# A change to a kernel

A Trainium2 kernel in Tile for eight cores. Each change is traced through the code before it is run; then its result is given, and at the end why.

## The inputs

From the reference program:

~~~python
kernel_name = 'mk_seq_postln_d1_jaxref_r4_98ecc4'
~~~

The reference program's inputs, by name, type and shape, before any split over the cores:

~~~text
L0_attn_hidden: bfloat16 [8, 512, 512]
L0_attn_time_decay: bfloat16 [512]
L0_attn_time_first: bfloat16 [512]
L0_attn_time_mix_key: bfloat16 [1, 1, 512]
L0_attn_time_mix_value: bfloat16 [1, 1, 512]
L0_attn_time_mix_receptance: bfloat16 [1, 1, 512]
L0_attn_Wk: bfloat16 [512, 512]
L0_attn_Wv: bfloat16 [512, 512]
L0_attn_Wr: bfloat16 [512, 512]
L0_attn_Wo: bfloat16 [512, 512]
L0_ffn_router_w: bfloat16 [8, 512]
L0_ffn_down_w: bfloat16 [8, 16, 512]
L0_ffn_up_w: bfloat16 [8, 512, 16]
~~~

## The kernel

This version passes the check below. Parts that the changes do not touch are left out, as marked.

~~~python
import heapq
import random
from concourse import mybir, bass
from concourse.libnrt import PhysicalAddress, get_dma_mask_from_physical, logical_to_physical_core_id
from concourse.masks import make_identity
A = mybir.AluOpType
AF = mybir.ActivationFunctionType
F32 = mybir.dt.float32
BF = mybir.dt.bfloat16
ET = mybir.EngineType
T = 512
H = 512
NC = 4
TC = 128
NT = T // TC
NEG = -1.0e38
RHO_MAX = 22.0
R_MAX = 20.0
S_MAX = 40.0
EPS = 1e-5
BANKS = 7
ROUNDS = 600
FILL = [13.6 + 0.3 * n for n in range(8)] + [46.0 + 0.8 * n for n in range(18)]
def input_shard_spec():
    return {"L0_attn_hidden": (("core_a", "core_b", "hbm"), None, None)}
class Op:
    __slots__ = ("engs", "reads", "writes", "fn", "preds", "succs", "prio", "n", "bank", "boost")
class Plan:
    LAT = 0.15
    PENALTY = {"V": 0.6}
    def __init__(self, arrivals):
        self.ops = []
        self.arrivals = arrivals
        self.group = ""
    def op(self, engs, reads, writes, fn, bank=None):
        o = Op()
        o.engs, o.reads, o.writes, o.fn, o.bank, o.boost = engs, list(reads), list(writes), fn, bank, self.group
        o.n = len(self.ops)
        self.ops.append(o)
    def link(self):
        ops = self.ops
        self.users = users = {}
        last_w, readers = {}, {}
        for o in ops:
            o.preds, o.succs = set(), set()
            for r in o.reads:
# ... lines 47 to 49 left out
            for w in o.writes:
                if w in last_w:
                    o.preds.add(last_w[w])
                for p in readers.get(w, []):
                    if p is not o:
                        o.preds.add(p)
                last_w[w] = o
                readers[w] = []
# ... lines 58 to 60 left out
            for p in o.preds:
                p.succs.add(o)
        for o in reversed(ops):
            o.prio = min(o.engs.values()) + max([s.prio + self.LAT for s in o.succs], default=0.0)
    def order(self, key):
        ops, users = self.ops, self.users
        free, busy = BANKS, {}
        left = {}
        for o in ops:
            if o.bank:
                left[o.bank] = len(users[o.bank])
        done, start = {}, {}
        npred = {o.n: len(o.preds) for o in ops}
        ready_at = {}
        for o in ops:
            if not o.preds:
                ready_at[o.n] = max([self.arrivals.get(r, 0.0) for r in o.reads], default=0.0)
        eng_free = {}
        pend = set(ready_at)
        events = [0.0]
        released = []
        seq = []
        t = 0.0
        while pend or len(seq) < len(ops):
# ... lines 85 to 93 left out
            while again:
                again = False
                cand = sorted((n for n in pend if ready_at[n] <= t + 1e-9), key=lambda n: (-key[n], n))
                for n in cand:
                    o = ops[n]
                    if o.bank and o.bank not in busy and free <= 0:
                        continue
                    best = min(o.engs, key=lambda e: max(eng_free.get(e, 0.0), t) + o.engs[e] + self.PENALTY.get(e, 0.0))
                    if eng_free.get(best, 0.0) > t + 1e-9:
                        continue
                    c = o.engs[best]
                    if o.bank and o.bank not in busy:
                        busy[o.bank] = True
                        free -= 1
                    eng_free[best] = t + c
                    seq.append((t, n, best))
                    pend.discard(n)
                    heapq.heappush(events, t + c)
# ... lines 112 to 117 left out
                    for s in sorted(o.succs, key=lambda q: q.n):
                        npred[s.n] -= 1
                        ready_at[s.n] = max(ready_at.get(s.n, 0.0), t + c + self.LAT)
                        if npred[s.n] == 0:
                            a = max([self.arrivals.get(r, 0.0) for r in s.reads], default=0.0)
                            ready_at[s.n] = max(ready_at[s.n], a)
                            pend.add(s.n)
                            heapq.heappush(events, ready_at[s.n])
                    again = True
                    break
            for n in pend:
                if ready_at[n] > t:
                    heapq.heappush(events, ready_at[n])
        return t, seq
    def search(self, rounds):
        self.link()
        rng = random.Random(1)
        names = sorted({o.boost for o in self.ops})
        best = None
        cur = {g: 0.0 for g in names}
        noise = [0.0] * len(self.ops)
        for i in range(rounds):
            trial, tn = dict(cur), list(noise)
            if i:
                if rng.random() < 0.5:
                    g = rng.choice(names)
                    trial[g] += rng.gauss(0, 3.0)
                else:
                    for _ in range(rng.randint(1, 8)):
                        tn[rng.randrange(len(tn))] += rng.gauss(0, 3.0)
            end, seq = self.order([o.prio + trial[o.boost] + tn[o.n] for o in self.ops])
            if best is None or end <= best[0]:
                best = (end, seq)
                cur, noise = trial, tn
        return best
    def issue(self):
        for t, n, e in self.search(ROUNDS)[1]:
            if self.ops[n].fn is not None:
                self.ops[n].fn(e)
def kernel(tc, ins, outs):
    nc = tc.nc
    V, S, P, PE, SP = nc.vector, nc.scalar, nc.gpsimd, nc.tensor, nc.sync
    out = outs[0]
    x_d = ins["L0_attn_hidden"]
    S.preload_act_table_set("natural_log_exp_and_others")
    with (
        tc.sbuf_pool(name="const", bufs=1) as cp,
        tc.psum_pool(name="ps", bufs=1) as pp,
        nc.allow_low_precision(reason="bf16 intermediates"),
    ):
        sb = {}
        def st(name, shape, dt=BF):
            sb[name] = cp.tile(shape, dt, name=name)
            return sb[name]
        x = st("x", [128, NT, H])
        w = {nm: st(nm, [128, NC, H]) for nm in ("Wk", "Wv", "Wr", "Wo")}
        vec, vec2 = st("vec", [12, 128]), st("vec2", [8, 128])
        dwn, rwn, upn = st("dwn", [128, H]), st("rwn", [8, H]), st("upn", [128, NC, 8, 16])
        def rows(nm):
            ap = ins["L0_attn_" + nm]
            ap = ap[0, 0, :] if len(ap.shape) == 3 else ap[:]
            return ap.rearrange("(c p) -> c p", p=128)
        def loadw(nm, lo=0, hi=H):
            SP.dma_start(out=w[nm][:, :, lo:hi], in_=ins["L0_attn_" + nm].rearrange("(c p) f -> p c f", p=128)[:, :, lo:hi])
        SP.dma_start(out=x[:, 0, :], in_=x_d[0, 0:128, :])
        S.dma_start(out=vec[0:4, :], in_=rows("time_mix_key"))
        SP.dma_start(out=x[:, 1, :], in_=x_d[0, 128:256, :])
        loadw("Wk", 0, 256)
        S.dma_start(out=vec[4:8, :], in_=rows("time_mix_value"))
        S.dma_start(out=vec[8:12, :], in_=rows("time_mix_receptance"))
        S.dma_start(out=vec2[4:8, :], in_=rows("time_first"))
        SP.dma_start(out=vec2[0:4, :], in_=rows("time_decay"))
        loadw("Wk", 256, 512)
        loadw("Wv")
        loadw("Wr")
        for j in range(2, NT):
            SP.dma_start(out=x[:, j, :], in_=x_d[0, 128 * j:128 * j + 128, :])
        loadw("Wo")
        SP.dma_start(out=dwn[:], in_=ins["L0_ffn_down_w"].rearrange("e i h -> (e i) h"))
        SP.dma_start(out=rwn[:], in_=ins["L0_ffn_router_w"][:, :])
        for e in range(8):
            SP.dma_start(out=upn[:, :, e, :], in_=ins["L0_ffn_up_w"][e].rearrange("(c p) i -> p c i", p=128))
        arrivals = {"x0": 12.5, "x1": 12.6, "Wk0": 13.5, "Wk1": 14.3, "vec": 13.5, "vec2": 14.2, "Wv": 16.0, "Wr": 17.6, "x2": 18.0, "x3": 18.4,
                    "Wo": 20.0, "dwn": 20.5, "upn": 23.0}
        pl = Plan(arrivals)
        op = pl.op
        ident = st("ident", [128, 128])
        make_identity(nc, ident[:])
        zero = st("zero", [128, 512])
        V.memset(zero[:], 0.0)
        c20 = st("c20", [128, 1], F32)
        V.memset(c20[:], R_MAX)
        c22 = st("c22", [128, 1], F32)
        V.memset(c22[:], RHO_MAX)
        ceps = st("ceps", [128, 1], F32)
        V.memset(ceps[:], EPS)
        tdl = st("tdl", [128, 128])
        V.memset(tdl[:], 0.0)
        ones = st("ones", [128, 128])
        V.memset(ones[:], 1.0 / H)
        HT = st("HT", [128, NC, T + 1])
        HD, HK, HV, HR, Y = (st(nm, [128, NC, T]) for nm in ("HD", "HK", "HV", "HR", "Y"))
        MX, NU, DE = (st(nm, [128, NC, T + 1]) for nm in ("MX", "NU", "DE"))
# ... lines 221 to 225 left out
        P.tensor_scalar(out=nident[:], in0=ident[:], scalar1=-1.0, scalar2=0.0, op0=A.mult, op1=A.add)
        sel = st("sel", [128, NC, 256])
        P.tensor_tensor(out=sel[:], in0=ident[:, 0:4].unsqueeze(2).to_broadcast([128, NC, 256]),
                        in1=ident[:, 32:36].unsqueeze(2).to_broadcast([128, NC, 256]), op=A.add)
        EV = {"V": V, "P": P}
        bank = {}
        def ps(key, shape, dt):
            if key not in bank:
                bank[key] = pp.tile(shape, dt, name=key, tag="b", bufs=BANKS)
            return bank[key]
        def evac(e, out, in_, scale=1.0):
            if e == "S":
                S.activation(out=out, in_=in_, func=AF.Copy, scale=scale)
            elif scale == 1.0:
                V.tensor_copy(out=out, in_=in_)
            else:
                V.tensor_scalar(out=out, in0=in_, scalar1=scale, scalar2=None, op0=A.mult)
        pw = pp.tile([128, 512], F32, name="pw", tag="w", bufs=1)
        for n in range(8):
            PE.matmul(pw[:], lhsT=zero[:, 0:128], rhs=zero[:], start=True, stop=True)
        cv = st("cv", [128, 12], F32)
        td, tfc, tde, tp = st("td", [128, NC], F32), st("tfc", [128, NC], F32), st("tde", [4, 128], F32), st("tp", [128, NC], F32)
        op({"PE": 0.12}, ["vec"], ["pv"], lambda e: PE.transpose(ps("pv", [128, 12], BF)[:], vec[:], ident[0:12, 0:12]), bank="pv")
        op({"V": 0.08}, ["pv"], ["cv"], lambda e: V.tensor_copy(out=cv[:], in_=bank["pv"][:]))
        op({"PE": 0.12}, ["vec2"], ["pv2"], lambda e: PE.transpose(ps("pv2", [128, 8], BF)[:], vec2[:], ident[0:8, 0:8]), bank="pv2")
        op({"S": 0.06}, ["pv2"], ["tp"], lambda e: S.activation(out=tp[:], in_=bank["pv2"][:, 0:4], func=AF.Exp))
        op({"V": 0.07}, ["pv2"], ["tfc"], lambda e: V.tensor_copy(out=tfc[:], in_=bank["pv2"][:, 4:8]))
        op({"V": 0.07}, ["tp"], ["td"], lambda e: V.tensor_scalar(out=td[:], in0=tp[:], scalar1=-1.0, scalar2=None, op0=A.mult))
        op({"S": 0.2}, ["vec2"], ["tde"], lambda e: S.activation(out=tde[:], in_=vec2[0:4, :], func=AF.Exp))
        op({"V": 0.135}, ["tde"], ["tdl0"], lambda e: V.tensor_scalar(out=tdl[0:4, :], in0=tde[:], scalar1=-1.0, scalar2=None, op0=A.mult))
        op({"V": 0.2}, ["tde", "tdl0"], ["tdl"], lambda e: V.scalar_tensor_tensor(out=tdl[32:36, :], in0=tde[:], scalar=-1.0, in1=tdl[0:4, :], op0=A.mult, op1=A.subtract))
        def trans(j):
            def mm(e):
                t = ps(f"ph{j}", [128, NC, TC], BF)
                for c in range(NC):
                    PE.transpose(t[:, c, :], x[:, j, 128 * c:128 * c + 128], ident[:])
            op({"PE": 0.27}, [f"x{j}"], [f"ph{j}"], mm, bank=f"ph{j}")
            op({"S": 0.48, "V": 0.335}, [f"ph{j}"], [f"HT{j}"],
               lambda e: evac(e, HT[:, :, TC * j + 1:TC * j + 1 + TC], bank[f"ph{j}"][:]))
        def hts(t0, tn):
            return [f"HT{j}" for j in range(max(0, (t0 - 1) // TC), (t0 + tn - 1) // TC + 1)]
        def diff(t0, tn, eng):
            op({eng: tn * 4 * (0.00215 if eng == "P" else 0.0006)}, hts(t0, tn), [f"HD{t0}"],
               lambda e: EV[eng].tensor_tensor(out=HD[:, :, t0:t0 + tn], in0=HT[:, :, t0 + 1:t0 + 1 + tn], in1=HT[:, :, t0:t0 + tn], op=A.subtract))
        def mix(n, M, t0, tn, eng):
            for i in range(NC):
                def f(e, i=i):
                    o, d, m = M[:, i, t0:t0 + tn], HD[:, i, t0:t0 + tn], cv[:, 4 * n + i:4 * n + i + 1]
                    if e == "S":
                        S.activation(out=o, in_=d, func=AF.Copy, scale=m)
                    else:
                        EV[e].tensor_scalar(out=o, in0=d, scalar1=m, scalar2=1.0, op0=A.mult, op1=A.mult)
                op({"P": 0.23 + tn * 0.00085, "V": 0.14 if tn == 128 else 0.2, "S": 0.14 + tn * 0.00105}, [f"HD{t0}", "cv"], [f"M{n}{i}@{t0}"], f)
            op({"P": tn * 4 * 0.00215, "V": tn * 4 * 0.0006}, [f"M{n}{i}@{t0}" for i in range(NC)] + hts(t0, tn), [f"M{n}@{t0}"],
               lambda e: EV[e].tensor_tensor(out=M[:, :, t0:t0 + tn], in0=M[:, :, t0:t0 + tn], in1=HT[:, :, t0:t0 + tn], op=A.add))
        wak = st("wak", [128, NC, H])
        def prescale_k(h):
            for c in range(NC):
                def f(e, c=c):
                    o, i, m = wak[:, c, 256 * h:256 * h + 256], w["Wk"][:, c, 256 * h:256 * h + 256], cv[:, c:c + 1]
                    if e == "S":
                        S.activation(out=o, in_=i, func=AF.Copy, scale=m)
                    else:
                        EV[e].tensor_scalar(out=o, in0=i, scalar1=m, scalar2=1.0, op0=A.mult, op1=A.mult)
                op({"V": 0.2, "S": 0.4, "P": 0.45}, [f"Wk{h}", "cv"], [f"wak{h}{c}"], f)
        DR, UP, dr, dm = st("DR", [128, NC, 137]), st("UP", [128, H]), st("dr", [128, NC, 136]), st("dm", [128, 136])
        V.memset(DR[:, :, 136:137], -1.0 / H)
        def ffn_weights():
            pl.group = "ffn"
            def mm(e):
                pd = ps("pd", [128, NC, 136], BF)
                for c in range(NC):
                    PE.transpose(pd[:, c, 0:128], dwn[:, 128 * c:128 * c + 128], ident[:])
                    PE.transpose(pd[:, c, 128:136], rwn[:, 128 * c:128 * c + 128], ident[0:8, 0:8])
            op({"PE": 0.5}, ["dwn"], ["pd"], mm, bank="pd")
            def ev(e):
                evac(e, dr[:, :, 0:128], bank["pd"][:, :, 0:128], -1.0)
                evac(e, dr[:, :, 128:136], bank["pd"][:, :, 128:136])
            op({"S": 0.56, "V": 0.42}, ["pd"], ["dr"], ev)
            def mm2(e):
                pm = ps("pm", [128, 136], F32)
                for c in range(NC):
                    PE.matmul(pm[:], lhsT=ones[:], rhs=dr[:, c, :], start=(c == 0), stop=(c == NC - 1))
            op({"PE": 0.3}, ["dr"], ["pm"], mm2, bank="pm")
            op({"S": 0.2, "V": 0.2}, ["pm"], ["dm"], lambda e: evac(e, dm[:], bank["pm"][:]))
            op({"P": 1.17}, ["dr", "dm"], ["DR"], lambda e: P.tensor_tensor(out=DR[:, :, 0:136], in0=dr[:], in1=dm[:].unsqueeze(1).to_broadcast([128, NC, 136]), op=A.subtract))
            def mm3(e):
                pu = ps("pu", [128, NC, 128], BF)
                for c in range(NC):
                    PE.transpose(pu[:, c, :], upn[:, c, :, :].rearrange("p e i -> p (e i)"), ident[:])
            op({"PE": 0.27}, ["upn"], ["pu"], mm3, bank="pu")
            op({"S": 0.48, "V": 0.335}, ["pu"], ["UP"], lambda e: evac(e, UP[:], bank["pu"][:].rearrange("p c h -> p (c h)"), -1.0))
        class Piece:
            def __init__(self, nm, t0, tn, c0, nch, before, mt):
                self.nm, self.t0, self.tn, self.c0, self.nch, self.before, self.mt = nm, t0, tn, c0, nch, before, mt
                self.cs = range(c0, c0 + nch)
                self.size = nch * tn
            def cur(self, t):
                return t[:, self.c0:self.c0 + self.nch, self.t0 + 1:self.t0 + 1 + self.tn]
            def prv(self, t):
                return t[:, self.c0:self.c0 + self.nch, self.t0:self.t0 + self.tn]
            def tile(self, nm, dt=BF):
                return st(f"{nm}_{self.nm}", [128, self.nch, self.tn], dt)
            def bank(self, nm):
                return ps(f"{nm}_{self.nm}", [128, self.nch, self.tn], F32)
            def keys(self, nm):
                return [f"{nm}{c}_{self.nm}" for c in self.cs]
            def prevs(self, nm):
                return [f"{nm}{c}_{b.nm}" for b in self.before for c in b.cs if c in self.cs]
        def proj(q):
            k = "_" + q.nm
            pl.group = "proj" + q.nm
            r = q.size / 512
            mmc = q.tn * 0.000515
            wks = [f"Wk{h}" for h in range(2) if any(c // 2 == h for c in q.cs)]
            def mv(nm, M, W):
                def f(e):
                    b = q.bank(nm)
                    for n, o in enumerate(q.cs):
                        for i in range(NC):
                            PE.matmul(b[:, n, :], lhsT=w[W][:, i, 128 * o:128 * o + 128], rhs=M[:, i, q.t0:q.t0 + q.tn], start=(i == 0), stop=(i == NC - 1))
                return f
            if q.t0 == 0:
                h = q.c0 // 2
                def mk1(e):
                    b = q.bank("psk")
                    for n, o in enumerate(q.cs):
                        for i in range(NC):
                            PE.matmul(b[:, n, :], lhsT=w["Wk"][:, i, 128 * o:128 * o + 128], rhs=HT[:, i, 0:q.tn], start=(i == 0), stop=False)
                        for i in range(NC):
                            PE.matmul(b[:, n, :], lhsT=wak[:, i, 128 * o:128 * o + 128], rhs=HD[:, i, 0:q.tn], start=False, stop=(i == NC - 1))
                op({"PE": 8 * q.nch * mmc}, wks + hts(0, q.tn) + [f"wak{h}{c}" for c in range(NC)] + [f"HD{q.mt}"], ["psk" + k], mk1, bank="psk" + k)
            else:
                op({"PE": 4 * q.nch * mmc}, wks + [f"M0@{q.mt}"], ["psk" + k], mv("psk", HK, "Wk"), bank="psk" + k)
            q.kb = q.tile("kb")
            op({"S": 0.05 + 0.43 * r, "V": 0.06 + 0.54 * r}, ["psk" + k], ["kb" + k], lambda e: evac(e, q.kb[:], bank["psk" + k][:]))
            op({"PE": 4 * q.nch * mmc}, ["Wv", f"M1@{q.mt}"], ["psv" + k], mv("psv", HV, "Wv"), bank="psv" + k)
            q.vs = q.tile("vs")
            op({"S": 0.05 + 0.43 * r, "V": 0.06 + 0.54 * r}, ["psv" + k], ["vs" + k], lambda e: evac(e, q.vs[:], bank["psv" + k][:]))
            op({"PE": 4 * q.nch * mmc}, ["Wr", f"M2@{q.mt}"], ["psr" + k], mv("psr", HR, "Wr"), bank="psr" + k)
            q.rb, q.er = q.tile("rb", F32), q.tile("er")
            def rclamp(e):
                if e == "S":
                    S.activation(out=q.rb[:], in_=bank["psr" + k][:], func=AF.Relu, bias=c20[:])
                else:
                    V.tensor_scalar(out=q.rb[:], in0=bank["psr" + k][:], scalar1=R_MAX, scalar2=0.0, op0=A.add, op1=A.max)
            op({"S": 0.14 + 0.43 * r, "V": 0.06 + 0.54 * r}, ["psr" + k], ["rb" + k], rclamp)
            op({"S": 0.14 + 0.47 * r}, ["rb" + k], ["er" + k], lambda e: S.activation(out=q.er[:], in_=q.rb[:], func=AF.Exp, scale=-1.0, bias=c20[:]))
            op({"P": 0.1 + 0.48 * r, "V": 0.06 + 0.14 * r}, ["er" + k], ["eq" + k],
               lambda e: EV[e].tensor_scalar(out=q.er[:], in0=q.er[:], scalar1=1.0, scalar2=1.0, op0=A.mult, op1=A.add))
        def wkv(q):
            pl.group = "wkv" + q.nm
            k = "_" + q.nm
            t0, tn, r = q.t0, q.tn, q.size / 512
            sc = 0.11 + tn * 0.00208
            TT = {"V": 0.065 + 0.27 * r, "P": 0.08 + 1.03 * r}
            for n, c in enumerate(q.cs):
                op({"V": sc}, ["kb" + k, "td"] + [p for p in q.prevs("MX") if p.startswith(f"MX{c}_")], [f"MX{c}{k}"],
                   lambda e, n=n, c=c: V.tensor_tensor_scan(out=MX[:, c, t0 + 1:t0 + 1 + tn], data0=td[:, c:c + 1].to_broadcast([128, tn]), data1=q.kb[:, n, :],
                                                            initial=MX[:, c, t0:t0 + 1], op0=A.add, op1=A.max))
            al, be, ra, rho = q.tile("al", F32), q.tile("be"), q.tile("ra", F32), q.tile("rho")
            mxs = q.keys("MX")
            def ma(e):
                b = q.bank("psa")
                PE.matmul(b[:], lhsT=tdl[:], rhs=sel[:, q.c0:q.c0 + q.nch, 0:tn], start=True, stop=False)
                PE.matmul(b[:], lhsT=ident[:], rhs=q.prv(MX), start=False, stop=False)
                PE.matmul(b[:], lhsT=nident[:], rhs=q.cur(MX), start=False, stop=True)
            op({"PE": 0.79 * r}, mxs + ["tdl"], ["psa" + k], ma, bank="psa" + k)
            op({"S": 0.05 + 0.43 * r}, ["psa" + k], ["al" + k], lambda e: S.activation(out=al[:], in_=bank["psa" + k][:], func=AF.Exp))
            rbe = q.tile("rbe", F32)
            def mb(e):
                q.beta_in = rbe
                if e == "P":
                    P.tensor_tensor(out=rbe[:], in0=q.kb[:], in1=q.cur(MX), op=A.subtract)
                else:
                    q.beta_in = b = q.bank("psb")
                    PE.matmul(b[:], lhsT=ident[:], rhs=q.kb[:], start=True, stop=False)
                    PE.matmul(b[:], lhsT=nident[:], rhs=q.cur(MX), start=False, stop=True)
            op({"PE": 0.53 * r, "P": 0.08 + 1.03 * r}, mxs + ["kb" + k], ["psb" + k], mb, bank="psb" + k)
            op({"S": 0.05 + 0.43 * r}, ["psb" + k], ["be" + k], lambda e: S.activation(out=be[:], in_=q.beta_in[:], func=AF.Exp))
            op({"P": 0.08 + 1.03 * r}, ["kb" + k] + mxs, ["rd" + k], lambda e: P.tensor_tensor(out=ra[:], in0=q.kb[:], in1=q.prv(MX), op=A.subtract))
            for n, c in enumerate(q.cs):
                op({"V": 0.07 + tn * 0.00053}, ["rd" + k, "tfc"], [f"ra{n}" + k],
                   lambda e, n=n, c=c: V.tensor_scalar(out=ra[:, n, :], in0=ra[:, n, :], scalar1=tfc[:, c:c + 1], scalar2=RHO_MAX, op0=A.add, op1=A.min))
            op({"S": 0.05 + 0.47 * r}, [f"ra{n}" + k for n in range(q.nch)], ["rho" + k], lambda e: S.activation(out=rho[:], in_=ra[:], func=AF.Exp))
            for n, c in enumerate(q.cs):
                op({"V": sc}, ["al" + k, "be" + k] + [p for p in q.prevs("DE") if p.startswith(f"DE{c}_")], [f"DE{c}{k}"],
                   lambda e, n=n, c=c: V.tensor_tensor_scan(out=DE[:, c, t0 + 1:t0 + 1 + tn], data0=al[:, n, :], data1=be[:, n, :],
                                                            initial=DE[:, c, t0:t0 + 1], op0=A.mult, op1=A.add))
            bv, dn, rr, yn = q.tile("bv"), q.tile("dn"), q.tile("rr"), q.tile("yn")
            lg = q.rb
            op(TT, ["be" + k, "vs" + k], ["bv" + k], lambda e: EV[e].tensor_tensor(out=bv[:], in0=be[:], in1=q.vs[:], op=A.mult))
            op(TT, ["rho" + k] + q.keys("DE"), ["dn" + k], lambda e: EV[e].tensor_tensor(out=dn[:], in0=rho[:], in1=q.prv(DE), op=A.add))
            op(TT, ["dn" + k, "eq" + k], ["dd" + k], lambda e: EV[e].tensor_tensor(out=dn[:], in0=dn[:], in1=q.er[:], op=A.mult))
            op({"S": 0.05 + 0.47 * r}, ["dd" + k], ["lg" + k], lambda e: S.activation(out=lg[:], in_=dn[:], func=AF.Ln))
            op({"S": 0.05 + 0.47 * r}, ["lg" + k], ["rr" + k], lambda e: S.activation(out=rr[:], in_=lg[:], func=AF.Exp, scale=-1.0))
            op(TT, ["rho" + k, "vs" + k], ["yr" + k], lambda e: EV[e].tensor_tensor(out=yn[:], in0=rho[:], in1=q.vs[:], op=A.mult))
            for n, c in enumerate(q.cs):
                op({"V": sc}, ["al" + k, "bv" + k] + [p for p in q.prevs("NU") if p.startswith(f"NU{c}_")], [f"NU{c}{k}"],
                   lambda e, n=n, c=c: V.tensor_tensor_scan(out=NU[:, c, t0 + 1:t0 + 1 + tn], data0=al[:, n, :], data1=bv[:, n, :],
                                                            initial=NU[:, c, t0:t0 + 1], op0=A.mult, op1=A.add))
            op(TT, ["yr" + k] + q.keys("NU"), ["yn" + k], lambda e: EV[e].tensor_tensor(out=yn[:], in0=yn[:], in1=q.prv(NU), op=A.add))
            op(TT, ["yn" + k, "rr" + k], ["Y" + k], lambda e: EV[e].tensor_tensor(out=q.prv(Y), in0=yn[:], in1=rr[:], op=A.mult))
        every = [cp.tile([128, 8, H], BF, name=f"every{j}") for j in range(NT)]
        ob = [cp.tile([128, H], BF, name=f"ob{j}") for j in range(NT)]
        def outp(j, ys, direct, last):
# ... lines 432 to 439 left out
            def mz(nm, stop):
                def f(e):
                    b = ps(nm + k, [128, H], F32)
                    PE.matmul(b[:], lhsT=ident[:], rhs=x[:, j, :], start=True, stop=False)
                    for i in range(NC):
                        PE.matmul(b[:], lhsT=Y[:, i, TC * j:TC * j + TC], rhs=w["Wo"][:, i, :], start=False, stop=(stop and i == NC - 1))
                return f
            if direct:
                def mt(e):
                    b = ps("pt" + k, [128, NC, TC], F32)
                    for o in range(NC):
                        PE.matmul(b[:, o, :], lhsT=x[:, j, 128 * o:128 * o + 128], rhs=ident[:], start=True, stop=False)
                        for i in range(NC):
                            PE.matmul(b[:, o, :], lhsT=w["Wo"][:, i, 128 * o:128 * o + 128], rhs=Y[:, i, TC * j:TC * j + TC], start=False, stop=(i == NC - 1))
                op({"PE": 1.32}, ["Wo", f"x{j}"] + ys, ["pt" + k], mt, bank="pt" + k)
                op({"PE": 1.32}, ["Wo", f"x{j}"] + ys, ["p1" + k], mz("p2", False), bank="p2" + k)
            else:
                op({"PE": 1.32}, ["Wo", f"x{j}"] + ys, ["pz" + k], mz("pz", True), bank="pz" + k)
                op({"S": 0.48, "V": 0.6}, ["pz" + k], ["zb" + k], lambda e: evac(e, zb[:], bank["pz" + k][:]))
                def mt(e):
                    b = ps("pt" + k, [128, NC, TC], BF)
                    for c in range(NC):
                        PE.transpose(b[:, c, :], zb[:, 128 * c:128 * c + 128], ident[:])
                op({"PE": 0.27}, ["zb" + k], ["pt" + k], mt, bank="pt" + k)
            op({"S": 0.48, "V": 0.6 if direct else 0.335}, ["pt" + k], ["zt" + k], lambda e: evac(e, zt[:], bank["pt" + k][:]))
            def mf(e):
                b = ps("pf" + k, [128, 288], F32)
                for o in range(NC):
                    PE.matmul(b[:, 128:256], lhsT=zt[:, o, :], rhs=zt[:, o, :], start=(o == 0), stop=(o == NC - 1))
                for o in range(NC):
                    PE.matmul(b[:, 0:128], lhsT=zt[:, o, :], rhs=DR[:, o, 0:128], start=(o == 0), stop=(o == NC - 1))
                for o in range(NC):
                    PE.matmul(b[:, 256:265], lhsT=zt[:, o, :], rhs=DR[:, o, 128:137], start=(o == 0), stop=(o == NC - 1))
            op({"PE": 0.75}, ["zt" + k, "DR"], ["pf" + k], mf, bank="pf" + k)
            negm, ss, msq, nbias, nbe = (sm[:, n:n + 1] for n in range(8, 13))
            op({"V": 0.07}, ["pf" + k], ["negm" + k], lambda e: V.tensor_copy(out=negm, in_=pf(264, 265)))
            op({"V": 0.26}, ["pf" + k], ["ss" + k],
               lambda e: V.scalar_tensor_tensor(out=jk[:], in0=pf(128, 256), scalar=1.0 / H, in1=ident[:], op0=A.mult, op1=A.mult, accum_out=ss))
            op({"S": 0.1}, ["negm" + k], ["msq" + k], lambda e: S.activation(out=msq, in_=negm, func=AF.Square))
            op({"V": 0.07}, ["msq" + k], ["nbias" + k], lambda e: V.tensor_scalar(out=nbias, in0=msq, scalar1=-1.0, scalar2=EPS, op0=A.mult, op1=A.add))
            op({"S": 0.19}, ["ss" + k, "nbias" + k], ["lnv" + k], lambda e: S.activation(out=lnv, in_=ss, func=AF.Ln, bias=nbias))
            op({"V": 0.13}, ["ss" + k, "nbias" + k], ["eb" + k], lambda e: V.tensor_scalar(out=eb, in0=ss, scalar1=nbias, scalar2=EPS, op0=A.add, op1=A.mult))
            op({"S": 0.1}, ["lnv" + k], ["rstd" + k], lambda e: S.activation(out=rstd, in_=lnv, func=AF.Exp, scale=-0.5))
            pf = lambda lo, hi: bank["pf" + k][:, lo:hi]
            op({"V": 0.08}, ["pf" + k], ["m8" + k], lambda e: V.max(out=m8[:], in_=pf(256, 264)))
            op({"V": 0.13}, ["m8" + k, "rstd" + k], ["nb" + k], lambda e: V.tensor_scalar(out=nb, in0=m8[:, 0:1], scalar1=rstd, scalar2=-1.0, op0=A.mult, op1=A.mult))
            op({"V": 0.26}, ["pf" + k, "rstd" + k], ["ea" + k], lambda e: V.tensor_scalar(out=e1[:], in0=pf(0, 128), scalar1=rstd, scalar2=S_MAX, op0=A.mult, op1=A.min))
            op({"S": 0.2}, ["ea" + k], ["eb1" + k], lambda e: S.activation(out=e1[:], in_=e1[:], func=AF.Exp))
            op({"S": 0.34}, ["pf" + k, "nb" + k], ["ee" + k], lambda e: S.activation(out=ee[:], in_=pf(256, 264), func=AF.Exp, scale=rstd, bias=nb, accum_out=zs))
            op({"S": 0.2}, ["eb1" + k], ["ec" + k], lambda e: S.activation(out=e1[:], in_=e1[:], func=AF.Ln, bias=1.0))
            op({"S": 0.2}, ["ec" + k], ["ed" + k], lambda e: S.activation(out=e1[:], in_=e1[:], func=AF.Exp, scale=-1.0))
            def gates(e):
                V.reciprocal(out=rz, in_=zs)
                V.scalar_tensor_tensor(out=gm[:], in0=pf(256, 264), scalar=m8[:, 1:2], in1=ee[:], op0=A.is_ge, op1=A.mult)
            op({"V": 0.22}, ["ee" + k, "m8" + k], ["gm" + k], gates)
            op({"V": 0.27}, ["gm" + k, "pf" + k], ["hg" + k],
               lambda e: V.scalar_tensor_tensor(out=hg[:], in0=pf(0, 128).rearrange("p (e i) -> p e i", e=8), scalar=rz,
                                                in1=gm[:].unsqueeze(2).to_broadcast([128, 8, 16]), op0=A.mult, op1=A.mult))
            op({"V": 0.2}, ["hg" + k, "ed" + k], ["ag" + k], lambda e: V.tensor_tensor(out=ag[:], in0=hg[:].rearrange("p e i -> p (e i)"), in1=e1[:], op=A.mult))
            op({"PE": 0.07}, ["ag" + k], ["pg" + k], lambda e: PE.transpose(ps("pg" + k, [128, 128], BF)[:], ag[:], ident[:]), bank="pg" + k)
            op({"V": 0.13, "S": 0.18}, ["pg" + k], ["agt" + k], lambda e: evac(e, agt[:], bank["pg" + k][:]))
            def m2(e):
                b = ps("p2" + k, [128, H], F32)
                if not direct:
                    PE.matmul(b[:], lhsT=ident[:], rhs=zb[:], start=True, stop=False)
                PE.matmul(b[:], lhsT=agt[:], rhs=UP[:], start=False, stop=True)
            if direct:
                op({"PE": 0.27}, ["agt" + k, "p1" + k, "UP"], ["p2" + k], m2, bank="p2" + k)
            else:
                op({"PE": 0.53}, ["agt" + k, "zb" + k, "UP"], ["p2" + k], m2, bank="p2" + k)
            def stats2(e):
                V.bn_stats(out=bs2[:], in_=bank["p2" + k][:])
                V.bn_aggr(out=mv2[:], in_=bs2[:])
# ... lines 513 to 523 left out
        with tc.collective(replica_groups=[list(range(8))], shared_outs=[e[:] for e in every], sems=NT) as cc:
            def send(j):
                t0 = TC * j
                def f(e):
                    for arm in tc.SwitchCoreId([ET.Pool, ET.SP], n=128):
                        rank = arm.logical % 8
                        root = arm.logical - rank
                        if rank == 0:
                            if j == 0:
                                cc.wait_entry_barrier(synchronizes=[every[0][:]])
                            SP.dma_start(out=out[0, t0:t0 + TC, :], in_=ob[j][:])
                            cc.wait_inc(cc.sems[j], 3 * 16 + 4 * 8, acquire=[every[j][:]])
                            SP.dma_start(out=out[1:, t0:t0 + TC, :].rearrange("r p f -> p r f"), in_=every[j][:, 1:, :])
                        else:
                            tp = logical_to_physical_core_id(root, 0)
                            pa = PhysicalAddress.from_phys(tp)
                            mask = get_dma_mask_from_physical(arm.pa.phys, tp)
                            cc.remote_dma(every[j][:, rank, :], ob[j][:], remote_sem=cc.sems[j], pid=pa.pnc, routing_id=pa.rid, dma_engine_mask=mask)
                op({"P": 0.5}, [f"ob{j}"] + ([f"sent{j - 1}"] if j else []), [f"sent{j}"], f)
                op({f"recv{j}": 3.0}, [f"sent{j}"], [f"recv{j}"], None)
                op({"store": 3.0}, [f"recv{j}"] + ([f"store{j - 1}"] if j else []), [f"store{j}"], None)
            qa = Piece("a", 0, 256, 0, 2, [], 0)
            qb = Piece("b", 0, 256, 2, 2, [], 0)
            qc = Piece("c", 256, 128, 0, 4, [qa, qb], 256)
            qd = Piece("d", 384, 128, 0, 4, [qc], 384)
            for j in range(NT):
                trans(j)
            diff(0, 256, "V")
            prescale_k(0)
            prescale_k(1)
            mix(1, HV, 0, 256, "V")
            mix(2, HR, 0, 256, "P")
            for t0 in (256, 384):
                diff(t0, 128, "P")
                mix(0, HK, t0, 128, "P")
                mix(1, HV, t0, 128, "P")
                mix(2, HR, t0, 128, "P")
            for q in (qa, qb, qc, qd):
                proj(q)
                wkv(q)
            ffn_weights()
            outp(0, ["Y_a", "Y_b"], False, False)
            outp(1, ["Y_a", "Y_b"], False, False)
            outp(2, ["Y_c"], False, False)
            outp(3, ["Y_d"], True, True)
            for j in range(NT):
                send(j)
            pl.group = "fill"
            for n, t in enumerate(FILL):
                arrivals[f"fill{n}"] = t
                op({"PE": 0.27}, [f"fill{n}"], [f"filled{n}"], lambda e: PE.matmul(pw[:], lhsT=zero[:, 0:128], rhs=zero[:], start=True, stop=True))
            with tc.manual_schedule(engines={ET.PE, ET.Activation, ET.DVE, ET.Pool}):
                pl.issue()
~~~

## The check

Each version is built for the chip and then run in the instruction-level simulator with its race detector on. The run must end, and the outputs must be finite and agree with the reference within bounds. A version can fail by a data race, a semaphore race, a deadlock, NaN or inf, wrong values, a read of memory that it has not written, or a refusal by the build. The simulator fills memory that was never written with NaN and refuses most reads of bytes that still belong to an earlier tile. Tile gives a tile its slot at its first write; tiles of one tag take their slots in the order in which the code first writes them, while other ready work may be reordered; a deadlock over slots is found when the kernel is built.

## Change 1, to the kernel above

~~~diff
--- before.py
+++ after.py
@@ -27,7 +27,6 @@
     __slots__ = ("engs", "reads", "writes", "fn", "preds", "succs", "prio", "n", "bank", "boost")
 class Plan:
     LAT = 0.15
-    PENALTY = {"V": 0.6}
     def __init__(self, arrivals):
         self.ops = []
         self.arrivals = arrivals
@@ -62,7 +61,7 @@
                 p.succs.add(o)
         for o in reversed(ops):
             o.prio = min(o.engs.values()) + max([s.prio + self.LAT for s in o.succs], default=0.0)
-    def order(self, key):
+    def order(self, key, pen):
         ops, users = self.ops, self.users
         free, busy = BANKS, {}
         left = {}
@@ -98,7 +97,7 @@
                     o = ops[n]
                     if o.bank and o.bank not in busy and free <= 0:
                         continue
-                    best = min(o.engs, key=lambda e: max(eng_free.get(e, 0.0), t) + o.engs[e] + self.PENALTY.get(e, 0.0))
+                    best = min(o.engs, key=lambda e: max(eng_free.get(e, 0.0), t) + o.engs[e] + pen.get(e, 0.0))
                     if eng_free.get(best, 0.0) > t + 1e-9:
                         continue
                     c = o.engs[best]
@@ -135,17 +134,19 @@
         names = sorted({o.boost for o in self.ops})
         best = None
         cur = {g: 0.0 for g in names}
+        cur.update({"*V": 0.6, "*P": 0.0, "*S": 0.0, "*PE": 0.0})
+        knobs = list(cur)
         noise = [0.0] * len(self.ops)
         for i in range(rounds):
             trial, tn = dict(cur), list(noise)
             if i:
                 if rng.random() < 0.5:
-                    g = rng.choice(names)
-                    trial[g] += rng.gauss(0, 3.0)
+                    g = rng.choice(knobs)
+                    trial[g] += rng.gauss(0, 0.3 if g[0:1] == "*" else 3.0)
                 else:
                     for _ in range(rng.randint(1, 8)):
                         tn[rng.randrange(len(tn))] += rng.gauss(0, 3.0)
-            end, seq = self.order([o.prio + trial[o.boost] + tn[o.n] for o in self.ops])
+            end, seq = self.order([o.prio + trial[o.boost] + tn[o.n] for o in self.ops], {g[1:]: v for g, v in trial.items() if g[0:1] == "*"})
             if best is None or end <= best[0]:
                 best = (end, seq)
                 cur, noise = trial, tn
@@ -171,7 +172,7 @@
             return sb[name]
         x = st("x", [128, NT, H])
         w = {nm: st(nm, [128, NC, H]) for nm in ("Wk", "Wv", "Wr", "Wo")}
-        vec, vec2 = st("vec", [12, 128]), st("vec2", [8, 128])
+        veck, vec2, vecv = st("veck", [4, 128]), st("vec2", [8, 128]), st("vecv", [8, 128])
         dwn, rwn, upn = st("dwn", [128, H]), st("rwn", [8, H]), st("upn", [128, NC, 8, 16])
         def rows(nm):
             ap = ins["L0_attn_" + nm]
@@ -179,26 +180,28 @@
             return ap.rearrange("(c p) -> c p", p=128)
         def loadw(nm, lo=0, hi=H):
             SP.dma_start(out=w[nm][:, :, lo:hi], in_=ins["L0_attn_" + nm].rearrange("(c p) f -> p c f", p=128)[:, :, lo:hi])
-        SP.dma_start(out=x[:, 0, :], in_=x_d[0, 0:128, :])
-        S.dma_start(out=vec[0:4, :], in_=rows("time_mix_key"))
-        SP.dma_start(out=x[:, 1, :], in_=x_d[0, 128:256, :])
+        def loadx(j):
+            SP.dma_start(out=x[:, j, :], in_=x_d[0, 128 * j:128 * j + 128, :])
+        loadx(0)
+        S.dma_start(out=veck[:], in_=rows("time_mix_key"))
         loadw("Wk", 0, 256)
-        S.dma_start(out=vec[4:8, :], in_=rows("time_mix_value"))
-        S.dma_start(out=vec[8:12, :], in_=rows("time_mix_receptance"))
+        loadw("Wk", 256, 512)
+        S.dma_start(out=vec2[0:4, :], in_=rows("time_decay"))
         S.dma_start(out=vec2[4:8, :], in_=rows("time_first"))
-        SP.dma_start(out=vec2[0:4, :], in_=rows("time_decay"))
-        loadw("Wk", 256, 512)
+        S.dma_start(out=vecv[0:4, :], in_=rows("time_mix_value"))
+        S.dma_start(out=vecv[4:8, :], in_=rows("time_mix_receptance"))
+        loadx(1)
+        loadx(2)
         loadw("Wv")
         loadw("Wr")
-        for j in range(2, NT):
-            SP.dma_start(out=x[:, j, :], in_=x_d[0, 128 * j:128 * j + 128, :])
+        loadx(3)
         loadw("Wo")
         SP.dma_start(out=dwn[:], in_=ins["L0_ffn_down_w"].rearrange("e i h -> (e i) h"))
         SP.dma_start(out=rwn[:], in_=ins["L0_ffn_router_w"][:, :])
         for e in range(8):
             SP.dma_start(out=upn[:, :, e, :], in_=ins["L0_ffn_up_w"][e].rearrange("(c p) i -> p c i", p=128))
-        arrivals = {"x0": 12.5, "x1": 12.6, "Wk0": 13.5, "Wk1": 14.3, "vec": 13.5, "vec2": 14.2, "Wv": 16.0, "Wr": 17.6, "x2": 18.0, "x3": 18.4,
-                    "Wo": 20.0, "dwn": 20.5, "upn": 23.0}
+        arrivals = {"x0": 12.3, "veck": 12.5, "Wk0": 13.4, "Wk1": 14.2, "vec2": 14.0, "x1": 14.5, "x2": 14.9, "vecv": 15.3, "Wv": 16.5, "Wr": 18.1, "x3": 18.5,
+                    "Wo": 20.1, "dwn": 20.6, "upn": 23.2}
         pl = Plan(arrivals)
         op = pl.op
         ident = st("ident", [128, 128])
@@ -245,8 +248,10 @@
             PE.matmul(pw[:], lhsT=zero[:, 0:128], rhs=zero[:], start=True, stop=True)
         cv = st("cv", [128, 12], F32)
         td, tfc, tde, tp = st("td", [128, NC], F32), st("tfc", [128, NC], F32), st("tde", [4, 128], F32), st("tp", [128, NC], F32)
-        op({"PE": 0.12}, ["vec"], ["pv"], lambda e: PE.transpose(ps("pv", [128, 12], BF)[:], vec[:], ident[0:12, 0:12]), bank="pv")
-        op({"V": 0.08}, ["pv"], ["cv"], lambda e: V.tensor_copy(out=cv[:], in_=bank["pv"][:]))
+        op({"PE": 0.12}, ["veck"], ["pv"], lambda e: PE.transpose(ps("pv", [128, 4], BF)[:], veck[:], ident[0:4, 0:4]), bank="pv")
+        op({"V": 0.08}, ["pv"], ["cv0"], lambda e: V.tensor_copy(out=cv[:, 0:4], in_=bank["pv"][:]))
+        op({"PE": 0.12}, ["vecv"], ["pv3"], lambda e: PE.transpose(ps("pv3", [128, 8], BF)[:], vecv[:], ident[0:8, 0:8]), bank="pv3")
+        op({"V": 0.08}, ["pv3"], ["cv1", "cv2"], lambda e: V.tensor_copy(out=cv[:, 4:12], in_=bank["pv3"][:]))
         op({"PE": 0.12}, ["vec2"], ["pv2"], lambda e: PE.transpose(ps("pv2", [128, 8], BF)[:], vec2[:], ident[0:8, 0:8]), bank="pv2")
         op({"S": 0.06}, ["pv2"], ["tp"], lambda e: S.activation(out=tp[:], in_=bank["pv2"][:, 0:4], func=AF.Exp))
         op({"V": 0.07}, ["pv2"], ["tfc"], lambda e: V.tensor_copy(out=tfc[:], in_=bank["pv2"][:, 4:8]))
@@ -264,10 +269,10 @@
                lambda e: evac(e, HT[:, :, TC * j + 1:TC * j + 1 + TC], bank[f"ph{j}"][:]))
         def hts(t0, tn):
             return [f"HT{j}" for j in range(max(0, (t0 - 1) // TC), (t0 + tn - 1) // TC + 1)]
-        def diff(t0, tn, eng):
-            op({eng: tn * 4 * (0.00215 if eng == "P" else 0.0006)}, hts(t0, tn), [f"HD{t0}"],
-               lambda e: EV[eng].tensor_tensor(out=HD[:, :, t0:t0 + tn], in0=HT[:, :, t0 + 1:t0 + 1 + tn], in1=HT[:, :, t0:t0 + tn], op=A.subtract))
-        def mix(n, M, t0, tn, eng):
+        def diff(t0, tn):
+            op({"P": tn * 4 * 0.00215, "V": 0.05 + tn * 4 * 0.00054}, hts(t0, tn), [f"HD{t0}"],
+               lambda e: EV[e].tensor_tensor(out=HD[:, :, t0:t0 + tn], in0=HT[:, :, t0 + 1:t0 + 1 + tn], in1=HT[:, :, t0:t0 + tn], op=A.subtract))
+        def mix(n, M, t0, tn):
             for i in range(NC):
                 def f(e, i=i):
                     o, d, m = M[:, i, t0:t0 + tn], HD[:, i, t0:t0 + tn], cv[:, 4 * n + i:4 * n + i + 1]
@@ -275,19 +280,9 @@
                         S.activation(out=o, in_=d, func=AF.Copy, scale=m)
                     else:
                         EV[e].tensor_scalar(out=o, in0=d, scalar1=m, scalar2=1.0, op0=A.mult, op1=A.mult)
-                op({"P": 0.23 + tn * 0.00085, "V": 0.14 if tn == 128 else 0.2, "S": 0.14 + tn * 0.00105}, [f"HD{t0}", "cv"], [f"M{n}{i}@{t0}"], f)
+                op({"P": 0.23 + tn * 0.00085, "V": 0.14 if tn == 128 else 0.2, "S": 0.14 + tn * 0.00105}, [f"HD{t0}", f"cv{n}"], [f"M{n}{i}@{t0}"], f)
             op({"P": tn * 4 * 0.00215, "V": tn * 4 * 0.0006}, [f"M{n}{i}@{t0}" for i in range(NC)] + hts(t0, tn), [f"M{n}@{t0}"],
                lambda e: EV[e].tensor_tensor(out=M[:, :, t0:t0 + tn], in0=M[:, :, t0:t0 + tn], in1=HT[:, :, t0:t0 + tn], op=A.add))
-        wak = st("wak", [128, NC, H])
-        def prescale_k(h):
-            for c in range(NC):
-                def f(e, c=c):
-                    o, i, m = wak[:, c, 256 * h:256 * h + 256], w["Wk"][:, c, 256 * h:256 * h + 256], cv[:, c:c + 1]
-                    if e == "S":
-                        S.activation(out=o, in_=i, func=AF.Copy, scale=m)
-                    else:
-                        EV[e].tensor_scalar(out=o, in0=i, scalar1=m, scalar2=1.0, op0=A.mult, op1=A.mult)
-                op({"V": 0.2, "S": 0.4, "P": 0.45}, [f"Wk{h}", "cv"], [f"wak{h}{c}"], f)
         DR, UP, dr, dm = st("DR", [128, NC, 137]), st("UP", [128, H]), st("dr", [128, NC, 136]), st("dm", [128, 136])
         V.memset(DR[:, :, 136:137], -1.0 / H)
         def ffn_weights():
@@ -345,18 +340,7 @@
                         for i in range(NC):
                             PE.matmul(b[:, n, :], lhsT=w[W][:, i, 128 * o:128 * o + 128], rhs=M[:, i, q.t0:q.t0 + q.tn], start=(i == 0), stop=(i == NC - 1))
                 return f
-            if q.t0 == 0:
-                h = q.c0 // 2
-                def mk1(e):
-                    b = q.bank("psk")
-                    for n, o in enumerate(q.cs):
-                        for i in range(NC):
-                            PE.matmul(b[:, n, :], lhsT=w["Wk"][:, i, 128 * o:128 * o + 128], rhs=HT[:, i, 0:q.tn], start=(i == 0), stop=False)
-                        for i in range(NC):
-                            PE.matmul(b[:, n, :], lhsT=wak[:, i, 128 * o:128 * o + 128], rhs=HD[:, i, 0:q.tn], start=False, stop=(i == NC - 1))
-                op({"PE": 8 * q.nch * mmc}, wks + hts(0, q.tn) + [f"wak{h}{c}" for c in range(NC)] + [f"HD{q.mt}"], ["psk" + k], mk1, bank="psk" + k)
-            else:
-                op({"PE": 4 * q.nch * mmc}, wks + [f"M0@{q.mt}"], ["psk" + k], mv("psk", HK, "Wk"), bank="psk" + k)
+            op({"PE": 4 * q.nch * mmc}, wks + [f"M0@{q.mt}"], ["psk" + k], mv("psk", HK, "Wk"), bank="psk" + k)
             q.kb = q.tile("kb")
             op({"S": 0.05 + 0.43 * r, "V": 0.06 + 0.54 * r}, ["psk" + k], ["kb" + k], lambda e: evac(e, q.kb[:], bank["psk" + k][:]))
             op({"PE": 4 * q.nch * mmc}, ["Wv", f"M1@{q.mt}"], ["psv" + k], mv("psv", HV, "Wv"), bank="psv" + k)
@@ -462,38 +446,33 @@
                         PE.transpose(b[:, c, :], zb[:, 128 * c:128 * c + 128], ident[:])
                 op({"PE": 0.27}, ["zb" + k], ["pt" + k], mt, bank="pt" + k)
             op({"S": 0.48, "V": 0.6 if direct else 0.335}, ["pt" + k], ["zt" + k], lambda e: evac(e, zt[:], bank["pt" + k][:]))
-            def mf(e):
-                b = ps("pf" + k, [128, 288], F32)
+            def mg(e):
+                b = ps("pg0" + k, [128, 288], F32)
                 for o in range(NC):
                     PE.matmul(b[:, 128:256], lhsT=zt[:, o, :], rhs=zt[:, o, :], start=(o == 0), stop=(o == NC - 1))
                 for o in range(NC):
-                    PE.matmul(b[:, 0:128], lhsT=zt[:, o, :], rhs=DR[:, o, 0:128], start=(o == 0), stop=(o == NC - 1))
+                    PE.matmul(b[:, 256:265], lhsT=zt[:, o, :], rhs=DR[:, o, 128:137], start=(o == 0), stop=(o == NC - 1))
+            op({"PE": 0.4}, ["zt" + k, "DR"], ["pg0" + k], mg, bank="pg0" + k)
+            def mf(e):
+                b = ps("pe" + k, [128, 128], F32)
                 for o in range(NC):
-                    PE.matmul(b[:, 256:265], lhsT=zt[:, o, :], rhs=DR[:, o, 128:137], start=(o == 0), stop=(o == NC - 1))
-            op({"PE": 0.75}, ["zt" + k, "DR"], ["pf" + k], mf, bank="pf" + k)
-            negm, ss, msq, nbias, nbe = (sm[:, n:n + 1] for n in range(8, 13))
-            op({"V": 0.07}, ["pf" + k], ["negm" + k], lambda e: V.tensor_copy(out=negm, in_=pf(264, 265)))
-            op({"V": 0.26}, ["pf" + k], ["ss" + k],
-               lambda e: V.scalar_tensor_tensor(out=jk[:], in0=pf(128, 256), scalar=1.0 / H, in1=ident[:], op0=A.mult, op1=A.mult, accum_out=ss))
-            op({"S": 0.1}, ["negm" + k], ["msq" + k], lambda e: S.activation(out=msq, in_=negm, func=AF.Square))
-            op({"V": 0.07}, ["msq" + k], ["nbias" + k], lambda e: V.tensor_scalar(out=nbias, in0=msq, scalar1=-1.0, scalar2=EPS, op0=A.mult, op1=A.add))
-            op({"S": 0.19}, ["ss" + k, "nbias" + k], ["lnv" + k], lambda e: S.activation(out=lnv, in_=ss, func=AF.Ln, bias=nbias))
-            op({"V": 0.13}, ["ss" + k, "nbias" + k], ["eb" + k], lambda e: V.tensor_scalar(out=eb, in0=ss, scalar1=nbias, scalar2=EPS, op0=A.add, op1=A.mult))
-            op({"S": 0.1}, ["lnv" + k], ["rstd" + k], lambda e: S.activation(out=rstd, in_=lnv, func=AF.Exp, scale=-0.5))
-            pf = lambda lo, hi: bank["pf" + k][:, lo:hi]
-            op({"V": 0.08}, ["pf" + k], ["m8" + k], lambda e: V.max(out=m8[:], in_=pf(256, 264)))
+                    PE.matmul(b[:], lhsT=zt[:, o, :], rhs=DR[:, o, 0:128], start=(o == 0), stop=(o == NC - 1))
+            op({"PE": 0.27}, ["zt" + k, "DR"], ["pe" + k], mf, bank="pe" + k)
+            pf = lambda lo, hi: bank["pg0" + k][:, lo:hi]
+            pe = lambda: bank["pe" + k][:]
+            op({"V": 0.08}, ["pg0" + k], ["m8" + k], lambda e: V.max(out=m8[:], in_=pf(256, 264)))
             op({"V": 0.13}, ["m8" + k, "rstd" + k], ["nb" + k], lambda e: V.tensor_scalar(out=nb, in0=m8[:, 0:1], scalar1=rstd, scalar2=-1.0, op0=A.mult, op1=A.mult))
-            op({"V": 0.26}, ["pf" + k, "rstd" + k], ["ea" + k], lambda e: V.tensor_scalar(out=e1[:], in0=pf(0, 128), scalar1=rstd, scalar2=S_MAX, op0=A.mult, op1=A.min))
+            op({"V": 0.26}, ["pe" + k, "rstd" + k], ["ea" + k], lambda e: V.tensor_scalar(out=e1[:], in0=pe(), scalar1=rstd, scalar2=S_MAX, op0=A.mult, op1=A.min))
             op({"S": 0.2}, ["ea" + k], ["eb1" + k], lambda e: S.activation(out=e1[:], in_=e1[:], func=AF.Exp))
-            op({"S": 0.34}, ["pf" + k, "nb" + k], ["ee" + k], lambda e: S.activation(out=ee[:], in_=pf(256, 264), func=AF.Exp, scale=rstd, bias=nb, accum_out=zs))
+            op({"S": 0.34}, ["pg0" + k, "nb" + k], ["ee" + k], lambda e: S.activation(out=ee[:], in_=pf(256, 264), func=AF.Exp, scale=rstd, bias=nb, accum_out=zs))
             op({"S": 0.2}, ["eb1" + k], ["ec" + k], lambda e: S.activation(out=e1[:], in_=e1[:], func=AF.Ln, bias=1.0))
             op({"S": 0.2}, ["ec" + k], ["ed" + k], lambda e: S.activation(out=e1[:], in_=e1[:], func=AF.Exp, scale=-1.0))
             def gates(e):
                 V.reciprocal(out=rz, in_=zs)
                 V.scalar_tensor_tensor(out=gm[:], in0=pf(256, 264), scalar=m8[:, 1:2], in1=ee[:], op0=A.is_ge, op1=A.mult)
             op({"V": 0.22}, ["ee" + k, "m8" + k], ["gm" + k], gates)
-            op({"V": 0.27}, ["gm" + k, "pf" + k], ["hg" + k],
-               lambda e: V.scalar_tensor_tensor(out=hg[:], in0=pf(0, 128).rearrange("p (e i) -> p e i", e=8), scalar=rz,
+            op({"V": 0.27}, ["gm" + k, "pe" + k], ["hg" + k],
+               lambda e: V.scalar_tensor_tensor(out=hg[:], in0=pe().rearrange("p (e i) -> p e i", e=8), scalar=rz,
                                                 in1=gm[:].unsqueeze(2).to_broadcast([128, 8, 16]), op0=A.mult, op1=A.mult))
             op({"V": 0.2}, ["hg" + k, "ed" + k], ["ag" + k], lambda e: V.tensor_tensor(out=ag[:], in0=hg[:].rearrange("p e i -> p (e i)"), in1=e1[:], op=A.mult))
             op({"PE": 0.07}, ["ag" + k], ["pg" + k], lambda e: PE.transpose(ps("pg" + k, [128, 128], BF)[:], ag[:], ident[:]), bank="pg" + k)
@@ -542,29 +521,24 @@
                 op({"P": 0.5}, [f"ob{j}"] + ([f"sent{j - 1}"] if j else []), [f"sent{j}"], f)
                 op({f"recv{j}": 3.0}, [f"sent{j}"], [f"recv{j}"], None)
                 op({"store": 3.0}, [f"recv{j}"] + ([f"store{j - 1}"] if j else []), [f"store{j}"], None)
-            qa = Piece("a", 0, 256, 0, 2, [], 0)
-            qb = Piece("b", 0, 256, 2, 2, [], 0)
-            qc = Piece("c", 256, 128, 0, 4, [qa, qb], 256)
-            qd = Piece("d", 384, 128, 0, 4, [qc], 384)
+            qa = Piece("a", 0, 128, 0, 4, [], 0)
+            qb = Piece("b", 128, 256, 0, 2, [qa], 128)
+            qc = Piece("c", 128, 256, 2, 2, [qa], 128)
+            qd = Piece("d", 384, 128, 0, 4, [qb, qc], 384)
             for j in range(NT):
                 trans(j)
-            diff(0, 256, "V")
-            prescale_k(0)
-            prescale_k(1)
-            mix(1, HV, 0, 256, "V")
-            mix(2, HR, 0, 256, "P")
-            for t0 in (256, 384):
-                diff(t0, 128, "P")
-                mix(0, HK, t0, 128, "P")
-                mix(1, HV, t0, 128, "P")
-                mix(2, HR, t0, 128, "P")
+            for t0, tn in ((0, 128), (128, 256), (384, 128)):
+                diff(t0, tn)
+                mix(0, HK, t0, tn)
+                mix(1, HV, t0, tn)
+                mix(2, HR, t0, tn)
             for q in (qa, qb, qc, qd):
                 proj(q)
                 wkv(q)
             ffn_weights()
-            outp(0, ["Y_a", "Y_b"], False, False)
-            outp(1, ["Y_a", "Y_b"], False, False)
-            outp(2, ["Y_c"], False, False)
+            outp(0, ["Y_a"], False, False)
+            outp(1, ["Y_b", "Y_c"], False, False)
+            outp(2, ["Y_b", "Y_c"], False, False)
             outp(3, ["Y_d"], True, True)
             for j in range(NT):
                 send(j)
~~~

### Trace

1. The diff, hunk by hunk.
   - `PENALTY` goes. `order` takes `pen`, and `search` gains the knobs `*V`, `*P`, `*S`, `*PE`. Only host-side scheduling is altered.
   - `vec` [12,128] becomes `veck` [4,128] and `vecv` [8,128]. The DMA order and `arrivals` change.
   - `pv` shrinks to [128,4] and a new bank `pv3` [128,8] appears. Key `cv` becomes `cv0`, `cv1`, `cv2`.
   - `diff` and `mix` lose the fixed engine. `wak` and `prescale_k` go.
   - `proj` uses `mv("psk", HK, "Wk")` for every piece.
   - In `outp`, bank `pf` splits into `pg0` [128,288] and `pe` [128,128]. The block of ops from `negm` to `rstd` disappears.
   - Pieces become a (0,128, 4 chunks), b and c (128,256, 2 chunks each) and d (384,128, 4 chunks). `diff`/`mix` run at 0, 128 and 384, and the `outp` keys follow.

2. Does the search still index correctly? `cur` holds the group names plus four star keys, and `trial[o.boost]` uses group names only. An empty group gives `g[0:1]` equal to `""`, so its width is 3.0. The penalty dictionary strips the star, and `pen.get(e, 0.0)` covers `recv0` and `store`. Host code only; no fault.

3. New vector loads. `veck[:]` gets 4 rows by `rows("time_mix_key")`. `vecv[0:4]` and `vecv[4:8]` are both filled, as are `vec2[0:4]` and `vec2[4:8]`. The transposes use `ident[0:4, 0:4]` and `ident[0:8, 0:8]`, matching 4 and 8 input partitions, with BF output to PSUM. `cv[:, 0:4]` and `cv[:, 4:12]` cover all 12 columns. `mix(n)` reads columns 4n to 4n+3 under `cv{n}`: n=0 gives 0..3, n=1 gives 4..7, n=2 gives 8..11. Each is written under the key waited for.

4. Pieces and ranges.
   - First: `hts(0,128)` gives j from max(0, -1)=0 to 127//128=0, so HT0. Column 0 of HT is initialised, if anywhere, in left-out lines that do not change.
   - Middle: `hts(128,256)` gives 127//128=0 to 383//128=2, so HT0, HT1, HT2. The subtraction reads HT columns 128..384, which those three fill (1..384).
   - Last: `hts(384,128)` gives 383//128=2 to 511//128=3.
   - Keys `M0@0`, `M0@128` and `M0@384` match `q.mt` of 0, 128, 128 and 384. HK at 0..127 is now written by `mix(0, HK, 0, 128)`; nothing printed still names `wak`.

5. Scan state across pieces. b starts at `MX[:, c, 128:129]`, the last column of a (0+1+127=128). `prevs` of b gives MX0_a and MX1_a; of c, MX2_a and MX3_a. d has `before` [qb, qc] and starts at column 384, the last one of b and c (128+256). All four chunks are found, c 0,1 from b and 2,3 from c. `sel[:, q.c0:q.c0+q.nch, 0:tn]` with tn=256 fits. Banks are [128,2,256] or [128,4,128] fp32, 2048 bytes, one bank each. The chain holds.

6. `outp` dependencies. Tile row 0 covers columns 0..127, key `Y_a`. Rows 1 and 2 cover 128..383, keys `Y_b`, `Y_c`. Row 3 uses `Y_d`. The coverage is complete.

7. PSUM split. `pg0` uses columns 128..264, two accumulation groups one after the other, the second `start` coming after the first group has ended. The Trainium skill's PSUM page says `first_mm` clears bits, not data, so the finished Gram block survives. `pe` has its own bank. Seven tag `b` slots plus `pw` remain 8 banks. `hg` and `ea` read `pe()` after key `pe`; `m8`, `ee` and the gates read `pg0` columns 256..263, written by `mg`. Nothing fails here.

8. Who writes `rstd` now? The old writer was `S.activation(out=rstd, in_=lnv, func=AF.Exp, scale=-0.5)` under key `"rstd" + k`. The new block runs from `mf` to `pf = lambda`, `pe = lambda`, then directly to `m8`. The removed lines `negm`, `ss`, `msq`, `nbias`, `lnv`, `eb` and `rstd` do not reappear as added lines anywhere.

9. Could a hidden move supply them? Hunk offsets: -462/+446 is 16, the hunk drops 5 lines, and the next, -542/+521, is 21. The left-out lines of `outp` are therefore unchanged text. They sit in a version where the removed line produced `rstd`, and the tail after `stats2` runs after the second LayerNorm statistics, which themselves depend on the gates.

10. Who reads it? `nb` uses `scalar1=rstd`; `ea` uses `scalar1=rstd`; `ee` uses `scale=rstd`. Each lists `"rstd" + k` as a read. With no writer, the key seems to act like an arrival: `self.arrivals.get(r, 0.0)` gives 0.0, so those ops can issue once `m8`, `pe` or `pg0` is ready. (`link` is partly left out; external names such as `Wv` already pass through it with no writer.) No ordering line stops the read.

11. Is the storage written by another route? The removed `negm ... nbe` took `sm` columns 8..12, so the scalars `rstd`, `lnv`, `eb` probably sit in columns 0..7. The printed ops that could touch such columns first are `nb` and `ea`, which themselves read `rstd`; `ee`, with `accum_out=zs`, also reads it. `gates` writes `rz` only after `ee`. So the first access to `rstd` is a read of bytes no line has filled, for j=0 and equally for j=3. The Gram block in `pg0` columns 128..255 and column 264 now have no printed reader, which agrees with statistics dropped rather than moved.

12. Weighing. Scheduling, loads, pieces and PSUM hold. The missing producer of `rstd` is met on every schedule and every core, at the first `nb`, `ea` or `ee`; `eb` has lost its writer too. The memory holds NaN if the read is let through, so NaN in the gates and output would follow, but the read of unwritten memory comes first. The forecast is a failure by reading memory that was never written, with NaN as the nearer alternative.

Verdict before the run: it reads memory that it has not written, or goes out of bounds (chance of passing: 3 in 100).

### Result

The version read memory that it had not written, or went out of bounds.

~~~text
concourse.bass_interp.WorkerFailure: Worker process crashed during simulation: 1 (exit code 1), 2 (exit code 1), 3 (exit code 1), 4 (exit code 1), 5 (exit code 1), 6 (exit code 1), 7 (exit code 1), 8 (exit code 1)
Worker 1 raised RuntimeError: Attempt to read data for sbuf tensor sm_0_254 (id: 105) accessed memory that's uninitialized
(The other workers' errors are in this exception's `raised`, and on stderr.)
~~~

## Trying a fix

Steps 8 to 11 found it: `rstd` lost its writer. The uninitialized `sm_0_254` (id 105) is likely row 0's `sm` tile, read through `rstd`; workers 1 to 8 all crashed. The dropped statistics, `eb` included, must return, reading bank `pg0`, because `mg` now writes columns 128:256 and 264.

~~~diff
--- before.py
+++ after.py
@@ -461,4 +461,13 @@
             pf = lambda lo, hi: bank["pg0" + k][:, lo:hi]
             pe = lambda: bank["pe" + k][:]
+            negm, ss, msq, nbias, nbe = (sm[:, n:n + 1] for n in range(8, 13))
+            op({"V": 0.07}, ["pg0" + k], ["negm" + k], lambda e: V.tensor_copy(out=negm, in_=pf(264, 265)))
+            op({"V": 0.26}, ["pg0" + k], ["ss" + k],
+               lambda e: V.scalar_tensor_tensor(out=jk[:], in0=pf(128, 256), scalar=1.0 / H, in1=ident[:], op0=A.mult, op1=A.mult, accum_out=ss))
+            op({"S": 0.1}, ["negm" + k], ["msq" + k], lambda e: S.activation(out=msq, in_=negm, func=AF.Square))
+            op({"V": 0.07}, ["msq" + k], ["nbias" + k], lambda e: V.tensor_scalar(out=nbias, in0=msq, scalar1=-1.0, scalar2=EPS, op0=A.mult, op1=A.add))
+            op({"S": 0.19}, ["ss" + k, "nbias" + k], ["lnv" + k], lambda e: S.activation(out=lnv, in_=ss, func=AF.Ln, bias=nbias))
+            op({"V": 0.13}, ["ss" + k, "nbias" + k], ["eb" + k], lambda e: V.tensor_scalar(out=eb, in0=ss, scalar1=nbias, scalar2=EPS, op0=A.add, op1=A.mult))
+            op({"S": 0.1}, ["lnv" + k], ["rstd" + k], lambda e: S.activation(out=rstd, in_=lnv, func=AF.Exp, scale=-0.5))
             op({"V": 0.08}, ["pg0" + k], ["m8" + k], lambda e: V.max(out=m8[:], in_=pf(256, 264)))
             op({"V": 0.13}, ["m8" + k, "rstd" + k], ["nb" + k], lambda e: V.tensor_scalar(out=nb, in0=m8[:, 0:1], scalar1=rstd, scalar2=-1.0, op0=A.mult, op1=A.mult))
~~~

Every reader of `rstd` again follows `negm`, `ss`, `msq`, `nbias` and `lnv`, and all seven ops name the bank they read or an earlier result. Bank `pg0` lives longer, beside `pe`, within seven slots that the planner counts. The main risk is a fault elsewhere in the new pieces or load order that the crash hid; steps 3 to 7 give no sign of one. Chance of passing: 86 in 100.

The patched version passed the check.

The run confirms that the seven restored ops end the refused read and that the results agree in the simulator; the patched version was not run on a chip. The patch cures the fault: `rstd` is computed again, from bank `pg0`. It takes back only the removal of those seven ops; the split from `pe` and the rest of the change stay. Row 0 was a guess resting on left-out lines. The run did not test `eb` alone, whose readers are not printed.

## Why change 1 failed

The rule comes from the check: a version can fail by a read of memory that it has not written, and here that read is refused. Before the change, `nb` and `ea` listed `"rstd" + k`, which had a writer, and `ee` followed `nb`. Once the writer is gone, the key orders nothing. A chip would be harmed too: by the code, the gates would use whatever bytes lay in that column (not run).

The trace in hindsight. The forecast was right. Step 8 decided it: the only writer of `rstd` goes and no added line restores it. Two statements are false. Step 1 says that `mix` loses a fixed engine, but its `eng` argument was never used and its ops already offered several engines; only `diff` was fixed. The other is in step 10: "Each lists `"rstd" + k` as a read". Only `nb` and `ea` do; `ee` lists `["pg0" + k, "nb" + k]` and comes after `rstd` only through `nb`, so it cannot be the first reader either, as step 12 allows. The finding is untouched. The hunk arithmetic of step 9 recounts correctly: 462-446=16, 38-33=5, 542-521=21. Step 10 rested partly on the left-out lines of `link`, and step 11 guessed that `rstd` lies in `sm` columns 0 to 7; the message confirms the tensor `sm`, not the column. The patched version keeps the new pieces, loads and bank split and passes, which supports steps 2 to 7 in the simulator.

To carry over. When a hunk splits one result into two and rewrites the block behind it, list every scalar the removed ops wrote and find a remaining writer for each one still read; a dependency key with neither a writer nor an entry in `arrivals` orders nothing.
